# A change to a kernel

A Trainium2 kernel in raw Bass. Each change is traced through the code before it is run; then its result is given, and at the end why.

## The inputs

From the reference program:

~~~python
kernel_name = 'mk_gnn_resnorm_d2_gnn_r32_5ffcd7'
_drawn_inputs = setup_inputs
def setup_inputs(seed: int=0):
    np.random.seed(seed)
    _w = jnp.asarray
    def _rec_inputs():
        import jax
        import jax.numpy as jnp
        _gk = jax.random.key(seed)
        x = -0.000202 + 1 * jax.random.normal(jax.random.fold_in(_gk, 1), (3125, 128), jnp.float32)
        _s = jax.random.randint(jax.random.fold_in(_gk, 2), (50000,), 0, 3125, jnp.int32)
        _d = jax.random.randint(jax.random.fold_in(_gk, 3), (50000,), 0, 3125, jnp.int32)
        _loop = jnp.arange(3125, dtype=jnp.int32)
        src = jnp.concatenate([_s, _d, _loop])
        dst = jnp.concatenate([_d, _s, _loop])
        _o = jnp.argsort(dst, stable=True)
        src = src[_o]
        dst = dst[_o]
        return (x, src, dst)
    x, src, dst = _rec_inputs()
    def _L0_gnn_setup():
        import jax, jax.numpy as jnp
        import numpy as np
        K = 3
        ALPHA = 0.5
        key = jax.random.key(seed)
        k1, k2, k3, k4 = jax.random.split(key, 4)
        N, E, D_IN, D_OUT = (50000, 20000, 128, 128)
        h = jax.random.normal(k1, (N, D_IN), dtype=jnp.float32)
        W = jax.random.normal(k2, (D_OUT, D_IN), dtype=jnp.float32) * (1.0 / np.sqrt(D_IN))
        src = jax.random.randint(k3, (E,), 0, N, dtype=jnp.int64)
        dst = jax.random.randint(k4, (E,), 0, N, dtype=jnp.int64)
        return {'h': h, 'W': W, 'src': src, 'dst': dst}
    _L0_gnn_all = _L0_gnn_setup()
    _L0_gnn_in = {k: v for k, v in _L0_gnn_all.items() if k in ('W',)}
    del _L0_gnn_all
    def _L1_gnn_setup():
        import jax, jax.numpy as jnp
        import numpy as np
        N_NODES = 50000
        N_EDGES = 25000
        H = 128
        LN_EPS = 1e-05
        key = jax.random.key(seed)
        ks = jax.random.split(key, 8)
        x = jax.random.normal(ks[0], (N_NODES, H), dtype=jnp.float32)
        edge_index = jax.random.randint(ks[1], (2, N_EDGES), 0, N_NODES, dtype=jnp.int64)
        W1 = jax.random.normal(ks[2], (2 * H, H), dtype=jnp.float32) * 0.02
        b1 = jnp.zeros((H,), dtype=jnp.float32)
        W2 = jax.random.normal(ks[3], (H, 1), dtype=jnp.float32) * 0.02
        b2 = jnp.zeros((1,), dtype=jnp.float32)
        gamma = jnp.ones((H,), dtype=jnp.float32)
        beta = jnp.zeros((H,), dtype=jnp.float32)
        return {'x': x, 'edge_index': edge_index, 'W1': W1, 'b1': b1, 'W2': W2, 'b2': b2, 'gamma': gamma, 'beta': beta}
    _L1_gnn_all = _L1_gnn_setup()
    _L1_gnn_in = {k: v for k, v in _L1_gnn_all.items() if k in ('W1', 'b1', 'W2', 'b2', 'gamma', 'beta')}
    del _L1_gnn_all
    return {'x': x, 'src': src, 'dst': dst, 'L0_gnn_W': _L0_gnn_in['W'], 'L1_gnn_W1': _L1_gnn_in['W1'], 'L1_gnn_b1': _L1_gnn_in['b1'], 'L1_gnn_W2': _L1_gnn_in['W2'], 'L1_gnn_b2': _L1_gnn_in['b2'], 'L1_gnn_gamma': _L1_gnn_in['gamma'], 'L1_gnn_beta': _L1_gnn_in['beta']}
def setup_inputs(seed=0):
    import zlib
    import numpy as np
    out = dict(_drawn_inputs(seed))
    spreads = {'L1_gnn_b1': (0.0, 0.8), 'L1_gnn_gamma': (1.0, 0.2), 'L1_gnn_beta': (0.0, 0.1)}
    factors = {'L1_gnn_W1': 5.882, 'L1_gnn_W2': 5.657}
    for name, (base, spread) in spreads.items():
        noise = np.random.default_rng([zlib.crc32(name.encode()), seed]).standard_normal(out[name].shape)
        drawn = base * np.exp(spread * noise) if base else spread * noise
        out[name] = jnp.asarray(drawn.astype(out[name].dtype))
    for name, factor in factors.items():
        out[name] = (out[name] * factor).astype(out[name].dtype)
    return out
~~~

## The kernel

This version passes the check below. Parts that the changes do not touch are left out, as marked.

~~~python
import concourse.bass as bass
from concourse import mybir
from contextlib import ExitStack
def gnn_kernel(nc, x, src, dst, w0, w1, b1, w2, b2, gamma, beta, out):
    f32, i32 = mybir.dt.float32, mybir.dt.int32
    f16, f8 = mybir.dt.float16, mybir.dt.float8e4
    ALU, ACT = mybir.AluOpType, mybir.ActivationFunctionType
    ET = mybir.EngineType
    P = 128
    N, D = x.shape
    E = src.shape[0]
    NB = -(-N // P)
    NPAD = NB * P
    JW = 20
    CODES = NB * JW
    TPB = 4
    BPS = 4
    TPS = TPB * BPS
    BE = TPB * P
    SB = -(-E // (TPS * P))
    T = SB * TPS
    NBAT = SB * BPS
    TILES = -(-E // P)
    BATCHES = -(-TILES // TPB)
    TB = -(-T // P)
# ... lines 26 to 50 stand in the diff
            return ctx.enter_context(nc.sbuf_tensor(name, shape, dt))
        def sem(name):
            return ctx.enter_context(nc.semaphore(name))
        bank = [ctx.enter_context(nc.psum_tensor(f"bank{i}", [P, 512], f32)) for i in range(8)]
        src_table = nc.dram_tensor("src_table", (NPAD, 2 * D), f32, kind="Internal").ap()
        tgt_table = nc.dram_tensor("tgt_table", (NPAD, D), f32, kind="Internal").ap()
        xs = sb("xs", [P, NB, D], f32)
        hx_words = sb("hx", [P, max(NB * D, 3 * TB * P)], f32)
        hx = hx_words[:, 0:NB * D].rearrange("p (b k) -> p b k", k=D)
        ys_words = sb("ys", [P, max(NB * D, 2 * TB * P)], f32)
        ys = ys_words[:, 0:NB * D].rearrange("p (b k) -> p b k", k=D)
        UW = 2 * D + 2
        u0_words, u1_words = (sb(f"U{k}", [P, max(NB * UW // 2, 2 * TB * P)], f32) for k in range(2))
        U = [u[:, 0:NB * UW // 2].bitcast(f16).rearrange("p (b k) -> p b k", k=UW)
             for u in (u0_words, u1_words)]
        u8 = mybir.dt.uint8
        region = sb("region", [P, max(NB * NPAD // 4, 2 * TPS * 2 * D + 8192)], f32)
        count = region[:, 0:NB * NPAD // 4].bitcast(f8).rearrange("p (h d) -> p h d", h=NB)
        count_bytes = region[:, 0:NB * NPAD // 4].bitcast(u8).rearrange("p (h d) -> p h d", h=NB)
        def carve(block, taken, sizes, dt=f32):
            words = 1
            for n in sizes:
                words *= n
            view = block[:, taken[0]:taken[0] + words]
            taken[0] += words
            view = view.bitcast(dt) if dt != f32 else view
            if len(sizes) == 1:
                return view
            if len(sizes) == 2:
                return view.rearrange("p (a b) -> p a b", b=sizes[1])
            return view.rearrange("p (a b c) -> p a b c", b=sizes[1], c=sizes[2])
        aggT = sb("aggT", [P, max(NPAD, TB * P)], f32)
        taken = [0]
        G = carve(region, taken, [2 * TPS, 2 * D])
# ... lines 85 to 92 left out
        taken = [0]
# ... lines 94 to 102 left out
        rows = carve(ys_words, [0], [2, TB, P], i32)
# ... lines 104 to 126 stand in the diff
        eps = sb("eps", [P, 1], f32)
        w0s = sb("w0s", [P, D], f32)
        w0T = sb("w0T", [P, D], f32)
        w1s = sb("w1s", [P, 2, D], f32)
# ... lines 131 to 139 stand in the diff
        nout = sb("nout", [P, NB], f32)
# ... lines 141 to 161 left out
        fmv = [[sb(f"fmv{r}{i}", [P, GROUP, 2], f32) for i in range(2)] for r in range(2)]
# ... lines 163 to 172 stand in the diff
        verdict = sb("verdict", [P, 2], f32)
# ... lines 174 to 182 left out
        consts_set = sem("consts_set")
        count_zeroed = sem("count_zeroed")
        rowf_ready = sem("rowf_ready")
        colf_psum = sem("colf_psum")
# ... lines 187 to 210 stand in the diff
        hop_drained = sem("hop_drained")
# ... lines 212 to 269 left out
        def chained(eng, name, before, length):
            done = [0]
            def link(ins=None):
                if ins is None:
                    assert done[0] == length, (name, done[0])
                    return
                done[0] += 1
# ... lines 277 to 285 stand in the diff
            for n in range(first, first + peeled):
                body(n, n % 2)
            if end - first > peeled:
# ... lines 289 to 294 stand in the diff
        def blk(a, b):
            return a[:, bass.ds(b, 1), :].rearrange("p o k -> p (o k)")
        def is_static(n):
            return isinstance(n, int)
# ... lines 299 to 310 left out
        def where_needed(eng):
            eng.wait_ge(flag_ready, 1)
# ... lines 313 to 315 left out
        GROUPS = [(g, min(g + GROUP, NB)) for g in range(0, NB, GROUP)]
# ... lines 317 to 320 left out
        def _(sp):
# ... lines 322 to 395 left out
            with where_needed(sp):
# ... lines 397 to 399 left out
                def general_tables(b):
                    sp.wait_ge(s_rows_ready, b + 1)
                    hold(sp, b)
                    here = bass.ds(b * P, P)
                    sp.dma_start(src_table[here, 0:D], Ps[0][:, :]).then_inc(s_rows_tabled, 16)
                    sp.dma_start(src_table[here, D:2 * D], t1[0][:, :]).then_inc(s_rows_tabled, 16)
                    sp.dma_start(tgt_table[here, :], Qs[0][:, :]).then_inc(s_rows_tabled, 16)
                over_blocks(sp, general_tables)
                def general_store(b):
# ... lines 409 to 411 left out
                    sp.dma_start(out[bass.ds(b * P, size), :], res[0][0:size, 0, :]).then_inc(s_stored, 16)
# ... lines 413 to 415 left out
        def _(g):
            nc.gpsimd.memset(rows[:, 0, E // (P * P):TB, :], NPAD).then_inc(pads_set, 1)
            nc.gpsimd.memset(rows[:, 1, E // (P * P):TB, :], N).then_inc(pads_set, 1)
            nc.gpsimd.memset(xs[:, NB - 1, :], 0.0).then_inc(pads_set, 1)
            nc.gpsimd.memset(ident[:, :], 0.0).then_inc(ident_zero, 1)
            nc.gpsimd.iota(iota[:, :], pattern=[[1, 512]], base=0, channel_multiplier=0,
                           allow_small_or_imprecise_dtypes=True)
# ... lines 423 to 428 stand in the diff
            g.wait_ge(ident_zero, 1)
            nc.gpsimd.affine_select(out=ident[:, :], in_=ident[:, :], compare_op=ALU.not_equal, fill=1.0,
# ... lines 431 to 456 stand in the diff
                  .then_inc(hx_ready, 1)
# ... lines 458 to 485 left out
            with where_needed(g):
# ... lines 487 to 489 left out
                for k in (HOP1, HOP2, HOP3, ATTENTION):
# ... lines 491 to 494 left out
                    def general_gather(t):
                        g.wait_ge(s_tile_done, k * TILES + t)
# ... lines 497 to 499 left out
                        g.wait_ge(s_listed, (k - HOP1) * TILES + t + 1)
                        hold(g, t)
                        table, width = (tgt_table, D) if k < ATTENTION else (src_table, 2 * D)
# ... lines 503 to 511 left out
                    over_tiles(g, general_gather)
# ... lines 513 to 519 stand in the diff
            nc.vector.tensor_single_scalar(ints[:, 0, :], r[:, 0, :], 7, ALU.logical_shift_right)
# ... lines 521 to 528 stand in the diff
            link(z)
# ... lines 530 to 606 stand in the diff
                dve.wait_ge(stored[0], stores(0, len(GROUPS)))
# ... lines 608 to 615 left out
                for k in PASSES:
                    def tile(t):
                        if not (k == 0 and is_static(t) and t == 0):
                            dve.wait_ge(s_tile_done, k * TILES + t)
# ... lines 620 to 691 left out
            def normalise(link, roots, to):
# ... lines 693 to 695 left out
                nc.vector.tensor_copy(mv[:, 2:3], mv[:, 1:2]).then_inc(s_root_asked, 1)
# ... lines 697 to 703 stand in the diff
            link(nc.vector.tensor_scalar(su[:, :], nout[:, :], USCALE, None, ALU.mult))
# ... lines 705 to 711 stand in the diff
                nc.vector.tensor_tensor(hx[:, b0:b_end, :], xs[:, b0:b_end, :],
                                        su[:, b0:b_end].unsqueeze(2).broadcast_to([P, b_end - b0, D]), ALU.mult)\
# ... lines 714 to 717 left out
            def scaled_sums(k, b, p, factor, plus, link):
# ... lines 719 to 721 left out
                nc.vector.scalar_tensor_tensor(
                    out=t2[p][:, :], in0=ps[:, 0:D], scalar=factor, in1=t1[p][:, :], op0=ALU.mult,
                    op1=ALU.add).then_inc(hop_drained, 1)
# ... lines 725 to 770 left out
            def hop2(c, p):
# ... lines 772 to 785 left out
                if normed:
# ... lines 787 to 794 left out
                    nc.vector.tensor_scalar(blk(ys, norm), v[:, :], mv[:, 0:1], mv[:, 3:4], ALU.subtract,
                                            ALU.mult).then_inc(y_ready, 1)
                    dve.wait_ge(y_ready, norm + 1)
            dve.wait_ge(w_loaded, 16 * 7)
            in_pairs(dve, hop0, 0, NB, 3)
# ... lines 800 to 809 stand in the diff
                                        place[q * QR:(q + 1) * QR, 0:1], float(-q * QR), ALU.add, ALU.add)
            in_pairs(dve, hop2, 0, NB, 5)
            for c in range(NB, NB + 3):
                hop2(c, c % 2)
            def scores(n, p, q):
# ... lines 815 to 818 left out
                nc.vector.tensor_tensor(
                    S[q % 2][:, 0:m, :], bank[q % 2][:, 0:m * P].rearrange("p (t k) -> p t k", t=m),
                    G[:, p * TPS + q * TPB:p * TPS + q * TPB + m, 0:D], ALU.add).then_inc(s_done, 1)
# ... lines 822 to 837 left out
            def add_sums(b, q, first_target):
# ... lines 839 to 843 left out
                at = aggT[:, bass.ds(first_target, JW)]
                nc.vector.tensor_tensor(at, bank[2 + q % 2][:, 0:JW], at, ALU.add).then_inc(agg_added, 1)
            def attend(n, p):
                begin = is_static(n) and n == 0
                first = load_four(ET.DVE, base[2], n, N)
                dve.wait_ge(win_loaded[p], 16 * BPS * (n - p) + 32 * batches_in(n))
                if not (is_static(n) and n < 2):
                    dve.wait_ge(s_psum, (n - 1) * BPS)
                nc.vector.tensor_scalar(ohT[p][:, :], dstb[p][:, :], rowid[:, bass.ds(n, 1)], None,
                                        ALU.is_equal).then_inc(ohT_ready, 1)
# ... lines 854 to 859 left out
                for q in range(batches_in(n)):
                    scores(n, p, q)
                    if not (begin and q == 0):
                        weigh(*((n, p, q - 1) if q else (n - 1, 1 - p, BPS - 1)))
# ... lines 864 to 870 stand in the diff
                    beyond[:, :].rearrange("p (b t) -> p b t", t=TPB), jT[:, :].rearrange("p (b t) -> p b t", t=TPB),
# ... lines 872 to 877 stand in the diff
                nc.vector.memset(largest[:, NB - 1:NB], 1.0)
                link(nc.vector.tensor_reduce(largest[:, 0:NB - 1], xs[:, 0:NB - 1, :], AX.X, ALU.max,
                                             apply_absolute_value=True))
                left = N - (NB - 1) * P
                link(nc.vector.tensor_reduce(largest[0:left, NB - 1:NB], xs[0:left, NB - 1, :], AX.X, ALU.max,
# ... lines 883 to 888 stand in the diff
                link(nc.vector.tensor_reduce(verdict[:, 0:1], excess[:, :], AX.X, ALU.max))
                link(nc.vector.tensor_scalar(verdict[:, 0:1], verdict[:, 0:1], 0.0, None, ALU.is_gt))
                nc.vector.tensor_copy(verdict_sums[:, :], verdict[:, :]).then_inc(verdict_ready, 1)
            def attend_and_more(n, p):
# ... lines 893 to 895 left out
                if is_static(n) and n == 4:
                    dve.wait_ge(verdict_ready, 1)
                    nc.vector.tensor_tensor(y_beta[:, :, :], ys[:, :, :],
# ... lines 899 to 905 stand in the diff
# ... lines 906 to 932 left out
            for step in range(len(GROUPS) + 2):
# ... lines 934 to 949 left out
                if 0 <= g < len(GROUPS):
                    b0, b_end = GROUPS[g]
# ... lines 952 to 960 left out
        def _(pe):
            pe.wait_ge(rowf_ready, 1)
            pe.wait_ge(consts_set, 1)
            def onto_partitions(a):
                for h, (k0, k1) in enumerate(HALVES):
                    for k in range(k0, k1):
                        z = nc.tensor.transpose(bank[2 * a + h][:, (k - k0) * P:(k - k0 + 1) * P],
                                                rowf[:, a, k * P:(k + 1) * P], ident[:, :])
                    z.then_inc(colf_psum, 1)
# ... lines 970 to 999 stand in the diff
                if step == 0:
# ... lines 1001 to 1003 left out
                    nc.tensor.transpose(bank[4][:, 0:P], t2[p][:, :], ident[:, :]).then_inc(x3T_psum, 1)
# ... lines 1005 to 1010 left out
                elif step == 2:
# ... lines 1012 to 1014 left out
                    nc.tensor.transpose(bank[7][:, 0:P], ys[:, b, :], ident[:, :]).then_inc(yT_psum, 1)
# ... lines 1016 to 1126 left out
        def _(act):
            def from_psum(a, nth):
                for h, (k0, k1) in enumerate(HALVES):
                    act.wait_ge(colf_psum, nth * len(HALVES) + h + 1)
                    if a == 2:
                        nc.scalar.copy(colf[:, k0 * P:k1 * P], bank[2 * a + h][:, 0:(k1 - k0) * P])\
# ... lines 1133 to 1225 stand in the diff
                    act.wait_ge(u_ready, NB + b - 1)
# ... lines 1227 to 1229 left out
                nc.scalar.sqrt(irt[:, bass.ds(b, 1)], bank[p][:, 2 * D:2 * D + 1]).then_inc(inroot_ready, 1)
            in_pairs(act, first_sums, 0, NB, 3)
            def node(c, p):
                if not (is_static(c) and c < 2):
# ... lines 1234 to 1237 left out
                    nc.scalar.copy(yT[:, :], bank[7][:, 0:P]).then_inc(yT_ready, 1)
# ... lines 1239 to 1339 left out
~~~

## The check

Each version is built for the chip and then run in the instruction-level simulator with its race detector on. The run must end, and the outputs must be finite and agree with the reference within bounds. A version can fail by a data race, a semaphore race, a deadlock, NaN or inf, wrong values, a read of memory that it has not written, or a refusal by the build. The simulator fills memory that was never written with NaN and refuses most reads of bytes that still belong to an earlier tile. The race detector takes semaphore waits and drains, with what follows from them, as order. Queue order serves between TensorE's matmuls and transposes, except in the row-tile case below; on another engine it does not order a compute instruction's write after an earlier compute instruction's read, whatever the distance. It also counts as data races, when nothing orders them, two engines on one PSUM bank and 32-partition quadrant, reads included; two matmuls from different row tiles of one tiling mode into one bank and quadrant; and two Pool instructions in which different Q7 cores both read or both write the same 16 partitions, the cores being counted from each operand's start partition. A wait on an engine's compute instruction covers its earlier compute instructions. Most reads of SBUF or PSUM bytes last written under another tensor's name are refused, padding included.

## Change 1, to the kernel above

~~~diff
--- before.py
+++ after.py
@@ -26,25 +26,23 @@
     QR = P // BPS
     LN_EPS = 1e-5
     USCALE = 32.0
-    NM = 8
     ROUND_UP = 1.0308
     DEGREE_LIMIT = 63.0
     X_MAX, X_MIN = 16.0, 1.0 / 16
     GROUP = 4
     assert D == P and CODES <= 512 and NB % 2 == 1 and SB % 2 == 1 and N + QR <= NPAD and SB >= 9
-    MAKER = "GGAGGAGGAGGADGAG"
-    LOTS = ((2, 5, 8), (11, 14))
-    assert len(MAKER) == TPS and all(MAKER[i] == "A" for lot in LOTS for i in lot)
+    TW = 7
+    GT = 2 * TPB
+    OFF_MAX = JW - TW
+    AWAY = 64.0
+    MW = NB * TW
+    assert TPS == 2 * GT and NB * TW + TW <= 2048 and 2 * NB <= AWAY and BATCHES % BPS == 2
     def tiles_in(n):
         return min(TPS, TILES - n * TPS) if isinstance(n, int) else TPS
     def tiles_of(b):
         return min(TPB, TILES - b * TPB) if isinstance(b, int) else TPB
     def batches_in(n):
         return min(BPS, BATCHES - n * BPS) if isinstance(n, int) else BPS
-    def made(n, i):
-        if MAKER[i] == "A":
-            return n * len(LOTS) + [i in lot for lot in LOTS].index(True) + 1
-        return n * MAKER.count(MAKER[i]) + MAKER[:i + 1].count(MAKER[i])
     ctx = ExitStack()
     with ctx:
         def sb(name, shape, dt):
@@ -104,23 +102,25 @@
         ints = carve(u1_words, [0], [2, TB * P], i32)
         rowf = carve(hx_words, [0], [3, TB * P])
         colf = carve(aggT, [0], [TB * P])
-        meta = sb("meta", [P, SB, 3, TPS], f32)
-        CODE, LOW, HIGH = range(3)
+        tbase = carve(u1_words, [0], [T])
+        offs = carve(u1_words, [T], [T])
+        apart = carve(u0_words, [0], [NBAT])
+        within = carve(u0_words, [NBAT], [T])
+        code = sb("code", [P, T], f16)
+        low = sb("low", [P, T], f16)
+        high = sb("high", [P, T], f16)
+        pass_on = sb("pass_on", [P, NBAT], f16)
+        offi = sb("offi", [1, T], i32)
         jT = sb("jT", [P, T], f32)
         idx = sb("idx", [P, T], i32)
         basebc = sb("basebc", [P, NBAT], f32)
         base = {k: sb(f"base{k}", [1, NBAT + 4], i32) for k in (0, 2)}
         rowid = sb("rowid", [P, SB], f32)
-        shared_at = sb("shared_at", [1, NBAT + 4], i32)
-        shared_is = sb("shared_is", [P, NBAT + 1], f32)
         step_f = sb("step_f", [P, NBAT], f32)
-        column = sb("column", [P, NB, 1], f32)
-        now = [sb(f"now{i}", [P, 3, TPS], f32) for i in range(2)]
-        now_g = [sb(f"now_g{i}", [P, TPS], f32) for i in range(2)]
-        now_a = [sb(f"now_a{i}", [P, TPS], f32) for i in range(2)]
-        away = sb("away", [P, 3, P], f16)
         one = sb("one", [P, 1], f32)
         iota = sb("iota", [P, 512], f16)
+        twice = sb("twice", [P, MW, 2], f16)
+        zeros = sb("zeros", [P, P], f16)
         ident = sb("ident", [P, P], f32)
         ones = sb("ones", [1, P], f32)
         place = sb("place", [P, 1], f32)
@@ -131,9 +131,10 @@
         vec = sb("vec", [P, 4, D], f32)
         B1, W2, GAMMA, BETA = range(4)
         b2s = sb("b2s", [P, 1], f32)
-        M = [sb(f"M{i}", [P, CODES], f16) for i in range(NM)]
-        L = sb("L", [P, TPS, P], f16)
-        H = [sb(f"H{i}", [P, NM, NB], f16) for i in range(TPS // NM)]
+        M = [sb(f"M{i}", [P, GT // 2, MW, 2], f16) for i in range(2)]
+        L = [sb(f"L{i}", [P, GT // 2, P, 2], f16) for i in range(2)]
+        H = [sb(f"H{i}", [P, GT // 2, NB, 2], f16) for i in range(2)]
+        K = [sb(f"K{i}", [P, NB, 2], f16) for i in range(2)]
         stage = [sb(f"stage{i}", [P, NB, JW], f8) for i in range(BPS)]
         deg = sb("deg", [P, NB], f32)
         rt = sb("rt", [P, NB], f32)
@@ -163,10 +164,11 @@
         fsd = [[sb(f"fsd{r}{i}", [P, GROUP], f32) for i in range(2)] for r in range(2)]
         frs = [[sb(f"frs{r}{i}", [P, GROUP], f32) for i in range(2)] for r in range(2)]
         fms = [[sb(f"fms{r}{i}", [P, GROUP], f32) for i in range(2)] for r in range(2)]
-        excess = sb("excess", [P, 5], f32)
+        excess = sb("excess", [P, 7], f32)
         taken = [0]
         widest = carve(hx_words, taken, [NBAT])
         beyond = carve(hx_words, taken, [T])
+        aside = carve(hx_words, taken, [T])
         y_beta = hx
         idxf = carve(hx_words, [0], [T])
         largest = sb("largest", [P, NB], f32)
@@ -187,24 +189,20 @@
         colf_ready = sem("colf_ready")
         w0T_psum = sem("w0T_psum")
         base_psum = sem("base_psum")
-        base_copied = sem("base_copied")
         base_ready = sem("base_ready")
-        now_ready = sem("now_ready")
+        tbase_ready = sem("tbase_ready")
+        low_ready = sem("low_ready")
         code_ready = sem("code_ready")
-        low_ready = {maker: sem(f"low_ready_{maker}") for maker in "DGA"}
-        now_g_ready = sem("now_g_ready")
-        now_a_ready = sem("now_a_ready")
-        away_ready = sem("away_ready")
-        hi_ready = sem("hi_ready")
-        tile_done = sem("tile_done")
-        carried = sem("carried")
-        column_read = sem("column_read")
+        high_ready = sem("high_ready")
+        pass_ready = sem("pass_ready")
+        group_done = sem("group_done")
+        batch_done = sem("batch_done")
         staged = sem("staged")
         count_copied = sem("count_copied")
         outdeg_ready = sem("outdeg_ready")
         outroot_ready = sem("outroot_ready")
         scaled = sem("scaled")
-        high_ready = sem("high_ready")
+        upper_ready = sem("upper_ready")
         hx_ready = sem("hx_ready")
         u_ready = sem("u_ready")
         hop_psum = sem("hop_psum")
@@ -277,9 +275,9 @@
                 ins.then_inc(chain[name], 1)
                 eng.wait_ge(chain[name], before + done[0])
             return link
-        def load_four(engine, table, n, most):
+        def load_four(engine, table, n, most, four=BPS):
             _, vals = nc.values_load_multi_w_load_instructions(
-                table[0:1, bass.ds(n * BPS, BPS)], engines=[engine], min_val=0, max_val=most,
+                table[0:1, bass.ds(n * four, four)], engines=[engine], min_val=0, max_val=most,
                 skip_runtime_bounds_check_because="targets lie in 0..N-1, padding is N, places are clamped")
             return vals
         def in_pairs(eng, body, first, end, peeled=1):
@@ -289,6 +287,11 @@
                 with eng.Fori(first + peeled, end - 1, 2) as i:
                     body(i, 1)
                     body(i + 1, 0)
+        def over_supers(eng, body):
+            body(0)
+            with eng.Fori(1, SB - 1, 1) as n:
+                body(n)
+            body(SB - 1)
         def hold(eng, n):
             if not is_static(n):
                 eng.nop(nofuse=True)
@@ -423,6 +426,9 @@
             nc.gpsimd.memset(ones[:, :], 1.0)
             nc.gpsimd.memset(eps[:, :], LN_EPS)
             nc.gpsimd.memset(one[:, :], 1.0)
+            nc.gpsimd.memset(zeros[:, :], 0.0)
+            nc.gpsimd.iota(twice[:, :, :], pattern=[[1, MW], [0, 2]], base=0, channel_multiplier=0,
+                           allow_small_or_imprecise_dtypes=True)
             nc.gpsimd.iota(place[:, :], pattern=[[0, 1]], base=0, channel_multiplier=1,
                            allow_small_or_imprecise_dtypes=True)
             nc.gpsimd.memset(U[0][:, :, 2 * D:2 * D + 2], 1.0)
@@ -431,26 +437,18 @@
                                     base=0, pattern=[[-1, P]], channel_multiplier=1).then_inc(consts_set, 1)
             nc.gpsimd.memset(region[:, ZEROED:NB * NPAD // 4], 0.0).then_inc(count_zeroed, 1)
             g.wait_ge(base_ready, 1)
-            def take(n, p):
-                nc.gpsimd.tensor_copy(now_g[p][:, :], meta[:, bass.ds(n, 1), LOW, :].rearrange(
-                    "p o t -> p (o t)")).then_inc(now_g_ready, 1)
-            take(0, 0)
-            def lows(n, p):
-                g.wait_ge(now_g_ready, n + 1)
-                mine = [i for i in range(tiles_in(n)) if MAKER[i] == "G"]
-                for i in mine:
-                    if not (is_static(n) and n == 0):
-                        g.wait_ge(tile_done, n * TPS + i - TPS + 1)
-                        hold(g, n)
-                    nc.gpsimd.tensor_scalar(L[:, i, :], iota[:, 0:P], now_g[p][:, i:i + 1], None,
-                                            ALU.is_equal).then_inc(low_ready["G"], 1)
-                    if i == mine[len(mine) // 2] and not (is_static(n) and n == SB - 1):
-                        if not (is_static(n) and n == 0):
-                            g.wait_ge(low_ready["G"], n * MAKER.count("G"))
-                        take(n + 1, 1 - p)
-            in_pairs(g, lows, 0, SB - 2)
-            lows(SB - 2, 1)
-            lows(SB - 1, 0)
+            g.wait_ge(count_zeroed, 2)
+            def windows(n):
+                first = load_four(ET.Pool, base[0], n, N)
+                for q in range(batches_in(n)):
+                    b = n * BPS + q
+                    g.wait_ge(staged, b + 1)
+                    if not (is_static(b) and b == 0):
+                        g.wait_ge(count_copied, b)
+                    hold(g, n)
+                    nc.gpsimd.tensor_copy(count_bytes[:, :, bass.ds(first[q], JW)],
+                                          stage[q][:, :, :].bitcast(u8)).then_inc(count_copied, 1)
+            over_supers(g, windows)
             for b0, b_end in GROUPS:
                 g.wait_ge(u_ready, b_end)
                 nc.gpsimd.tensor_scalar(hx[:, b0:b_end, :], hx[:, b0:b_end, :], 0.5, None, ALU.mult)\
@@ -513,7 +511,7 @@
         @block.vector
         def _(dve):
             nc.vector.memset(region[:, 0:ZEROED], 0.0).then_inc(count_zeroed, 1)
-            link = chained(dve, "prep", 0, 6)
+            link = chained(dve, "prep", 0, 8)
             dve.wait_ge(pads_set, 2)
             dve.wait_ge(idx_loaded, 16 * 2 * (bool(E // (P * P)) + bool((E % (P * P)) // P) + bool(E % P)))
             r = rows[:, :, :, :].rearrange("p a b i -> p a (b i)")
@@ -521,8 +519,6 @@
             nc.vector.tensor_copy(rowf[:, 2, :], r[:, 1, :])
             link(nc.vector.tensor_single_scalar(ints[:, 1, :], r[:, 0, :], P - 1, ALU.bitwise_and))
             nc.vector.tensor_copy(rowf[:, 0:2, :], ints[:, :, :]).then_inc(rowf_ready, 1)
-            nc.vector.memset(shared_at[0:1, :], 0)
-            nc.vector.memset(shared_is[:, :], 0.0)
             for k in base:
                 nc.vector.memset(base[k][0:1, 0:4], 0)
                 z = nc.vector.memset(base[k][0:1, NBAT:NBAT + 4], 0)
@@ -530,77 +526,44 @@
             dve.wait_ge(colf_ready, len(HALVES))
             for k in base:
                 nc.vector.tensor_copy(base[k][0:1, k:NBAT + k], colf[0:1, 0:T:TPB])
-            dve.wait_ge(base_copied, 1)
-            link(nc.vector.tensor_tensor(
-                jT[:, :].rearrange("p (b t) -> p b t", t=TPB), colf[:, 0:T].rearrange("p (b t) -> p b t", t=TPB),
-                basebc[:, :].unsqueeze(2).broadcast_to([P, NBAT, TPB]), ALU.subtract))
-            link(nc.vector.tensor_tensor(step_f[:, 1:NBAT], basebc[:, 1:NBAT], basebc[:, 0:NBAT - 1],
-                                         ALU.subtract))
-            nc.vector.tensor_scalar(shared_is[:, 1:NBAT], step_f[:, 1:NBAT], float(JW - 1), None, ALU.is_le)
-            nc.vector.tensor_scalar(shared_at[0:1, 1:NBAT], step_f[0:1, 1:NBAT], float(JW - 1), 0.0,
-                                    ALU.min, ALU.max)
+            dve.wait_ge(tbase_ready, 2)
+            def by_batch(a):
+                return a[:, 0:T].rearrange("p (b t) -> p b t", t=TPB)
+            link(nc.vector.tensor_copy(basebc[:, :], tbase[:, 0:T:TPB]))
+            base_of = basebc[:, :].unsqueeze(2).broadcast_to([P, NBAT, TPB])
+            nc.vector.tensor_tensor(by_batch(jT), by_batch(colf), base_of, ALU.subtract)
+            nc.vector.tensor_tensor(apart[:, 0:NBAT - 1], colf[:, TPB - 1:T - TPB:TPB], basebc[:, 1:NBAT],
+                                    ALU.not_equal)
+            nc.vector.memset(apart[:, NBAT - 1:NBAT], 1.0)
+            link(nc.vector.tensor_tensor(by_batch(offs), by_batch(tbase), base_of, ALU.subtract))
+            nc.vector.tensor_tensor(step_f[:, 1:NBAT], basebc[:, 1:NBAT], basebc[:, 0:NBAT - 1], ALU.subtract)
+            link(nc.vector.tensor_scalar_min(offs[:, :], offs[:, :], float(OFF_MAX)))
+            nc.vector.tensor_copy(offi[0:1, :], offs[0:1, :])
+            link(nc.vector.tensor_tensor(within[:, :], jT[:, :], offs[:, :], ALU.subtract))
             dve.wait_ge(colf_ready, 3 * len(HALVES))
             nc.vector.scalar_tensor_tensor(
-                out=meta[:, :, CODE, :], in0=meta[:, :, HIGH, :], scalar=float(JW),
-                in1=jT[:, :].rearrange("p (s t) -> p s t", t=TPS), op0=ALU.mult, op1=ALU.add)\
+                out=pass_on[:, :], in0=apart[:, :], scalar=AWAY, in1=high[:, TPB - 1:T:TPB], op0=ALU.mult, op1=ALU.add)
+            nc.vector.scalar_tensor_tensor(
+                out=code[:, :], in0=high[:, :], scalar=float(TW), in1=within[:, :], op0=ALU.mult, op1=ALU.add)\
                 .then_inc(base_ready, 1)
             dve.wait_ge(base_ready, 1)
             dve.wait_ge(consts_set, 1)
-            def read_shared(b, at, q):
-                if not (is_static(b) and b == 1):
-                    dve.wait_ge(carried, b - 1)
-                before = bank[(q - 1) % BPS][:, 0:CODES].rearrange("p (h j) -> p h j", j=JW)
-                nc.vector.tensor_scalar(column[:, :, :], before[:, :, bass.ds(at, 1)],
-                                        shared_is[:, bass.ds(b, 1)], None, ALU.mult).then_inc(column_read, 1)
-            def add_shared(b, q):
-                dve.wait_ge(tile_done, min((b + 1) * TPB, TILES) if is_static(b) else (b + 1) * TPB)
-                dve.wait_ge(column_read, b)
-                own = bank[q][:, 0:CODES].rearrange("p (h j) -> p h j", j=JW)[:, :, 0:1]
-                nc.vector.tensor_tensor(own, own, column[:, :, :], ALU.add).then_inc(carried, 1)
-            def take(n, p):
-                nc.vector.tensor_copy(now[p][:, :, :], meta[:, bass.ds(n, 1), :, :].rearrange(
-                    "p o a t -> p (o a) t")).then_inc(now_ready, 1)
-            take(0, 0)
-            def onehots(n, p):
-                at = load_four(ET.DVE, shared_at, n, JW - 1)
-                dve.wait_ge(now_ready, n + 1)
-                for i in range(tiles_in(n)):
-                    t = n * TPS + i
-                    if i % NM == 0:
-                        if not (is_static(n) and n == 0):
-                            dve.wait_ge(tile_done, t - TPS + NM)
-                        nc.vector.tensor_tensor(
-                            H[i // NM][:, :, :], iota[:, 0:NB].unsqueeze(1).broadcast_to([P, NM, NB]),
-                            now[p][:, HIGH, i:i + NM].unsqueeze(2).broadcast_to([P, NM, NB]),
-                            ALU.is_equal).then_inc(hi_ready, 1)
-                    if not (is_static(n) and t < NM):
-                        dve.wait_ge(tile_done, t - NM + 1)
-                    nc.vector.tensor_scalar(M[i % NM][:, :], iota[:, 0:CODES], now[p][:, CODE, i:i + 1], None,
-                                            ALU.is_equal).then_inc(code_ready, 1)
-                    if MAKER[i] == "D":
-                        nc.vector.tensor_scalar(L[:, i, :], iota[:, 0:P], now[p][:, LOW, i:i + 1], None,
-                                                ALU.is_equal).then_inc(low_ready["D"], 1)
-                    if i % TPB == 1 and i + 1 < tiles_in(n) and not (is_static(n) and t < 2 * TPB):
-                        add_shared(n * BPS + i // TPB - 1, (i // TPB - 1) % BPS)
-                    if i % TPB == 2 and not (is_static(n) and t < TPB):
-                        if is_static(n) and t < 2 * TPB:
-                            dve.wait_ge(tile_done, TPB)
-                        read_shared(n * BPS + i // TPB, at[i // TPB], i // TPB)
-                    if i == TPS // 2 + 1 or (i == tiles_in(n) - 1 and i < TPS // 2 + 1):
-                        if is_static(n) and n == SB - 1:
-                            continue
-                        if not (is_static(n) and n == 0):
-                            dve.wait_ge(code_ready, n * TPS)
-                            dve.wait_ge(low_ready["D"], n * MAKER.count("D"))
-                        take(n + 1, 1 - p)
-            in_pairs(dve, onehots, 0, SB - 2)
-            onehots(SB - 2, 1)
-            onehots(SB - 1, 0)
-            for b in range((TILES - 3) // TPB, BATCHES):
-                add_shared(b, b % BPS)
-                if b < BATCHES - 1:
-                    read_shared(b + 1, dve.value_load(shared_at[0:1, b + 1:b + 2], min_val=0, max_val=JW - 1),
-                                (b + 1) % BPS)
+            def one_hot(to, values, width, pairs):
+                return nc.vector.tensor_tensor(
+                    to, twice[:, 0:width, :].unsqueeze(1).broadcast_to([P, pairs, width, 2]),
+                    values.rearrange("p (a t) -> p a t", t=2).unsqueeze(2).broadcast_to([P, pairs, width, 2]),
+                    ALU.is_equal)
+            def onehots(n):
+                for h in range(tiles_in(n) // GT):
+                    if not (is_static(n) and n == 0):
+                        dve.wait_ge(group_done, 2 * n + h - 1)
+                    here = bass.ds(n * TPS + h * GT, GT)
+                    one_hot(L[h][:, :, :, :], low[:, here], P, GT // 2).then_inc(low_ready, 1)
+                    one_hot(M[h][:, :, :, :], code[:, here], MW, GT // 2).then_inc(code_ready, 1)
+                    one_hot(H[h][:, :, :, :], high[:, here], NB, GT // 2).then_inc(high_ready, 1)
+                    one_hot(K[h][:, :, :].unsqueeze(1), pass_on[:, bass.ds(n * BPS + 2 * h, 2)], NB, 1)\
+                        .then_inc(pass_ready, 1)
+            over_supers(dve, onehots)
             def general_vector(dve):
                 link = chained(dve, "s_set", 1, 10)
                 dve.wait_ge(chain["s_set"], 1)
@@ -697,7 +660,7 @@
                 dve.wait_ge(s_root_ready, roots + 1)
                 link(nc.vector.reciprocal(mv[:, 3:4], mv[:, 2:3]))
                 return nc.vector.tensor_scalar(to, v[:, :], mv[:, 0:1], mv[:, 3:4], ALU.subtract, ALU.mult)
-            dve.wait_ge(tile_done, TILES)
+            dve.wait_ge(batch_done, BATCHES)
             nc.vector.tensor_scalar_max(deg[:, :], bank[4][:, 0:NB], 1.0).then_inc(outdeg_ready, 1)
             dve.wait_ge(outroot_ready, 1)
             link(nc.vector.reciprocal(nout[:, :], rt[:, :]))
@@ -705,7 +668,7 @@
             dve.wait_ge(x_loaded, 32)
             def low_part(g):
                 b0, b_end = GROUPS[g]
-                dve.wait_ge(high_ready, g + 1)
+                dve.wait_ge(upper_ready, g + 1)
                 nc.vector.tensor_tensor(U[0][:, b0:b_end, D:2 * D], hx[:, b0:b_end, :], U[0][:, b0:b_end, 0:D],
                                         ALU.subtract).then_inc(u_ready, b_end - b0)
             for g, (b0, b_end) in enumerate(GROUPS):
@@ -800,10 +763,9 @@
             hop0(NB, NB % 2)
             in_pairs(dve, hop1, 0, NB)
             dve.wait_ge(u_ready, 3 * NB)
-            link = chained(dve, "prep", 6, 1)
+            link = chained(dve, "prep", 8, 1)
             link(nc.vector.scalar_tensor_tensor(
-                out=idxf[:, :].rearrange("p (s t) -> p s t", t=TPS), in0=meta[:, :, HIGH, :], scalar=float(P),
-                in1=meta[:, :, LOW, :], op0=ALU.mult, op1=ALU.add))
+                out=idxf[:, :], in0=high[:, :], scalar=float(P), in1=low[:, :], op0=ALU.mult, op1=ALU.add))
             nc.vector.tensor_scalar_min(idx[:, :], idxf[:, :], float(NPAD - 1)).then_inc(idx_ready, 1)
             for q in range(BPS):
                 nc.vector.tensor_scalar(rowid[q * QR:(q + 1) * QR, :], basebc[q * QR:(q + 1) * QR, q:NBAT:BPS],
@@ -864,7 +826,7 @@
                     if not (begin and q < 2):
                         add_sums(n * BPS + q - 2, q, first[q])
             def judge_input():
-                link = chained(dve, "verdict", 0, 8)
+                link = chained(dve, "verdict", 0, 9)
                 nc.vector.memset(widest[:, NBAT - 1:NBAT], float(JW - 1))
                 link(nc.vector.tensor_scalar_min(widest[:, 0:NBAT - 1], step_f[:, 1:NBAT], float(JW - 1)))
                 link(nc.vector.tensor_tensor(
@@ -872,6 +834,10 @@
                     widest[:, :].unsqueeze(2).broadcast_to([P, NBAT, TPB]), ALU.subtract))
                 AX = mybir.AxisListType
                 nc.vector.tensor_reduce(excess[:, 0:1], beyond[:, :], AX.X, ALU.max)
+                link(nc.vector.scalar_tensor_tensor(
+                    out=aside[:, :], in0=high[:, :], scalar=-float(TW), in1=code[:, :], op0=ALU.mult, op1=ALU.add))
+                nc.vector.tensor_reduce(excess[:, 5:6], aside[:, :], AX.X, ALU.max)
+                nc.vector.tensor_reduce(excess[:, 6:7], aside[:, :], AX.X, ALU.min, negate=True)
                 nc.vector.tensor_reduce(excess[:, 1:2], jT[:, :], AX.X, ALU.min, negate=True)
                 nc.vector.tensor_reduce(excess[:, 2:3], indeg[:, :], AX.X, ALU.max)
                 nc.vector.tensor_reduce(verdict[:, 1:2], indeg[:, :], AX.X, ALU.add)
@@ -883,6 +849,7 @@
                                              apply_absolute_value=True))
                 nc.vector.tensor_reduce(excess[:, 3:4], largest[:, :], AX.X, ALU.max)
                 link(nc.vector.tensor_reduce(excess[:, 4:5], largest[:, :], AX.X, ALU.min, negate=True))
+                nc.vector.tensor_scalar(excess[:, 5:6], excess[:, 5:6], float(TW - 1), None, ALU.subtract)
                 nc.vector.tensor_scalar(excess[:, 2:3], excess[:, 2:3], DEGREE_LIMIT, None, ALU.subtract)
                 nc.vector.tensor_scalar(excess[:, 3:4], excess[:, 3:4], X_MAX, None, ALU.subtract)
                 link(nc.vector.tensor_scalar(excess[:, 4:5], excess[:, 4:5], X_MIN, None, ALU.add))
@@ -899,7 +866,7 @@
                                             vec[:, BETA:BETA + 1, :].broadcast_to([P, NB, D]), ALU.add)
             in_pairs(dve, attend_and_more, 0, SB - 2, 5)
             dve.wait_ge(verdict_psum, 1)
-            link = chained(dve, "verdict", 8, 3)
+            link = chained(dve, "verdict", 9, 3)
             nc.vector.tensor_copy(flag_f[:, 0:1], bank[7][0:1, 0:1])
             link(nc.vector.tensor_scalar(flag_f[:, 1:2], bank[7][0:1, 1:2], float(E), None, ALU.not_equal))
             link(nc.vector.tensor_tensor(flag_f[:, 0:1], flag_f[:, 0:1], flag_f[:, 1:2], ALU.add))
@@ -970,30 +937,49 @@
             onto_partitions(2)
             onto_partitions(0)
             pe.wait_ge(colf_ready, len(HALVES))
-            nc.tensor.matmul(bank[6][:, 0:NBAT], ones[:, :], colf[0:1, 0:T:TPB], start=True, stop=True)\
-              .then_inc(base_psum, 1)
+            for h in range(2):
+                nc.tensor.matmul(bank[6 + h][:, 0:T // 2], ones[:, :], colf[0:1, h * (T // 2):(h + 1) * (T // 2)],
+                                 start=True, stop=True).then_inc(base_psum, 1)
             onto_partitions(1)
             pe.wait_ge(w_loaded, 16 * 7)
-            nc.tensor.transpose(bank[7][:, 0:P], w0s[:, :], ident[:, :]).then_inc(w0T_psum, 1)
             pe.wait_ge(colf_ready, 3 * len(HALVES))
-            def counts(n, p):
-                begin = is_static(n) and n == 0
-                for i in range(tiles_in(n)):
-                    t, q = n * TPS + i, i // TPB
-                    end = is_static(n) and t == TILES - 1
-                    if i % NM == 0:
-                        pe.wait_ge(hi_ready, n * (TPS // NM) + i // NM + 1)
-                    if i % TPB == 0 and not begin:
-                        pe.wait_ge(staged, n * BPS + q - BPS + 1)
-                    pe.wait_ge(code_ready, t + 1)
-                    pe.wait_ge(low_ready[MAKER[i]], made(n, i))
-                    nc.tensor.matmul(bank[q][:, 0:CODES], L[:, i, :], M[i % NM][:, :],
-                                     start=i % TPB == 0, stop=i % TPB == TPB - 1 or end)
-                    nc.tensor.matmul(bank[4][:, 0:NB], L[:, i, :], H[i // NM][:, i % NM, :],
-                                     start=begin and i == 0, stop=end).then_inc(tile_done, 1)
-            in_pairs(pe, counts, 0, SB - 2)
-            counts(SB - 2, 1)
-            counts(SB - 1, 0)
+            nc.tensor.transpose(bank[5][:, 0:P], w0s[:, :], ident[:, :]).then_inc(w0T_psum, 1)
+            pe.wait_ge(base_ready, 1)
+            def clear(q):
+                nc.tensor.matmul(bank[q][:, 0:CODES], zeros[:, :], iota[:, 0:CODES], start=True, stop=False)
+            clear(0)
+            def counts(n):
+                begin, final = is_static(n) and n == 0, is_static(n) and n == SB - 1
+                for h in range(tiles_in(n) // GT):
+                    pe.wait_ge(low_ready, 2 * n + h + 1)
+                    pe.wait_ge(code_ready, 2 * n + h + 1)
+                    pe.wait_ge(high_ready, 2 * n + h + 1)
+                    pe.wait_ge(pass_ready, 2 * n + h + 1)
+                    for c in range(2):
+                        q = 2 * h + c
+                        b = n * BPS + q
+                        end = final and q == batches_in(n) - 1
+                        at = load_four(ET.PE, offi, b, OFF_MAX, TPB)
+                        window = bank[q][:, 0:CODES].rearrange("p (h j) -> p h j", j=JW)
+                        for i in range(TPB):
+                            a, t = divmod(c * TPB + i, 2)
+                            nc.tensor.matmul(window[:, :, bass.ds(at[i], TW)], L[h][:, a, :, t], M[h][:, a, :, t],
+                                             start=False, stop=i == TPB - 1)
+                            z = nc.tensor.matmul(bank[4][:, 0:NB], L[h][:, a, :, t], H[h][:, a, :, t],
+                                                 start=begin and q == 0 and i == 0, stop=end and i == TPB - 1)
+                        z.then_inc(batch_done, 1)
+                        if end:
+                            continue
+                        q = (q + 1) % BPS
+                        if not (begin and b < BPS - 1):
+                            pe.wait_ge(staged, b - BPS + 2)
+                        clear(q)
+                        window = bank[q][:, 0:CODES].rearrange("p (h j) -> p h j", j=JW)
+                        z = nc.tensor.matmul(window[:, :, 0:1], L[h][:, GT // 4 * (c + 1) - 1, :, 1], K[h][:, :, c],
+                                             start=False, stop=False)
+                        if c == 1:
+                            z.then_inc(group_done, 1)
+            over_supers(pe, counts)
             SLOTS = ((NB // 12, 2, 3), (2 * NB // 5, 0, 1), (3 * NB // 4, 3, 3), (NB - 2, 1, 1))
             def node_step(step, b):
                 p = b % 2
@@ -1133,93 +1119,33 @@
                           .then_inc(colf_ready, 1)
                     else:
                         end = min(k1 * P, T)
-                        nc.scalar.copy(meta[:, k0 * P // TPS:end // TPS, HIGH if a == 0 else LOW, :],
-                                       bank[2 * a + h][:, 0:end - k0 * P].rearrange("p (s t) -> p s t", t=TPS))\
+                        nc.scalar.copy((high if a == 0 else low)[:, k0 * P:end], bank[2 * a + h][:, 0:end - k0 * P])\
                           .then_inc(colf_ready, 1)
             from_psum(2, 0)
-            act.wait_ge(base_psum, 1)
-            nc.scalar.copy(basebc[:, :], bank[6][:, 0:NBAT]).then_inc(base_copied, 1)
+            for h in range(2):
+                act.wait_ge(base_psum, h + 1)
+                nc.scalar.copy(tbase[:, h * (T // 2):(h + 1) * (T // 2)], bank[6 + h][:, 0:T // 2])\
+                  .then_inc(tbase_ready, 1)
             from_psum(0, 1)
             from_psum(1, 2)
             act.wait_ge(w0T_psum, 1)
-            nc.scalar.mul(w0T[:, :], bank[7][:, 0:D], 0.5)
-            act.wait_ge(base_ready, 1)
-            act.wait_ge(consts_set, 1)
-            def to_stage(b, q):
-                if is_static(b) and b == BATCHES - 1:
-                    act.wait_ge(carried, b)
-                else:
-                    act.wait_ge(column_read, b + 1)
-                if not (is_static(b) and b < BPS):
-                    act.wait_ge(count_copied, b - 3)
-                    hold(act, b)
-                nc.scalar.activation(stage[q][:, :, :],
-                                     bank[q][:, 0:CODES].rearrange("p (h j) -> p h j", j=JW),
-                                     ACT.Copy, scale=ROUND_UP, saturate=True).then_inc(staged, 1)
-            def to_window(b, q, to):
-                act.wait_ge(staged, b + 1)
-                if is_static(b) and b == 0:
-                    act.wait_ge(count_zeroed, 2)
-                else:
-                    act.wait_ge(count_copied, b)
-                nc.scalar.copy(count_bytes[:, :, bass.ds(to, JW)], stage[q][:, :, :].bitcast(u8))\
-                  .then_inc(count_copied, 1)
-            def take(n, p):
-                nc.scalar.copy(now_a[p][:, :], meta[:, bass.ds(n, 1), LOW, :].rearrange("p o t -> p (o t)"))\
-                  .then_inc(now_a_ready, 1)
-            take(0, 0)
-            def lows(n, p, k, between=None):
-                lot = [i for i in LOTS[k] if i < tiles_in(n)]
-                before = n * len(LOTS) + k
-                if lot and not (is_static(before) and before == 0):
-                    act.wait_ge(low_ready["A"], before)
-                for m, i in enumerate(lot):
-                    nc.scalar.activation(away[:, m, :], iota[:, 0:P], ACT.Square, bias=now_a[p][:, i:i + 1],
-                                         scale=-1.0).then_inc(away_ready, 1)
-                if between is not None:
-                    between()
-                if not lot:
-                    return
-                act.wait_ge(away_ready, n * MAKER.count("A") + sum(map(len, LOTS[:k])) + len(lot))
-                if not (is_static(n) and n == 0):
-                    act.wait_ge(tile_done, n * TPS + lot[-1] - TPS + 1)
-                step = LOTS[k][1] - LOTS[k][0]
-                nc.scalar.activation(L[:, lot[0]:lot[-1] + 1:step, :], away[:, 0:len(lot), :], ACT.Relu,
-                                     bias=one[:, 0:1], scale=-1.0).then_inc(low_ready["A"], 1)
-            act.wait_ge(now_a_ready, 1)
-            lows(0, 0, 0)
-            def lows_and_counts(n, p):
-                first = load_four(ET.Activation, base[2], n, N)
-                for q in range(BPS):
-                    there = q < tiles_in(n) // TPB and not (is_static(n) and n == 0 and q == 0)
-                    def windows():
-                        if there and not (is_static(n) and n == 0 and q == 1):
-                            to_window(n * BPS + q - 2, (q - 2) % BPS, first[q])
-                    if there:
-                        to_stage(n * BPS + q - 1, (q - 1) % BPS)
-                    if q == 0:
-                        lows(n, p, 1, windows)
-                        if not (is_static(n) and n == SB - 1):
-                            if not (is_static(n) and n == 0):
-                                act.wait_ge(away_ready, n * MAKER.count("A"))
-                            take(n + 1, 1 - p)
-                    elif q == 2 and not (is_static(n) and n == SB - 1):
-                        act.wait_ge(now_a_ready, n + 2)
-                        lows(n + 1, 1 - p, 0, windows)
-                    else:
-                        windows()
-            in_pairs(act, lows_and_counts, 0, SB - 2)
-            lows_and_counts(SB - 2, 1)
-            lows_and_counts(SB - 1, 0)
-            for b in range((TILES - TPB) // TPB - 1, BATCHES):
-                if b + 1 < BATCHES:
-                    to_stage(b + 1, (b + 1) % BPS)
-                to_window(b, b % BPS, act.value_load(base[2][0:1, b + 2:b + 3], min_val=0, max_val=N))
+            nc.scalar.mul(w0T[:, :], bank[5][:, 0:D], 0.5)
+            def to_stage(n):
+                for q in range(batches_in(n)):
+                    b = n * BPS + q
+                    act.wait_ge(batch_done, b + 1)
+                    if not (is_static(n) and n == 0):
+                        act.wait_ge(count_copied, b - BPS + 1)
+                    hold(act, n)
+                    nc.scalar.activation(stage[q][:, :, :],
+                                         bank[q][:, 0:CODES].rearrange("p (h j) -> p h j", j=JW),
+                                         ACT.Copy, scale=ROUND_UP, saturate=True).then_inc(staged, 1)
+            over_supers(act, to_stage)
             act.wait_ge(outdeg_ready, 1)
             nc.scalar.sqrt(rt[:, :], deg[:, :]).then_inc(outroot_ready, 1)
             for n, (b0, b_end) in enumerate(GROUPS):
                 act.wait_ge(scaled, n + 1)
-                nc.scalar.copy(U[0][:, b0:b_end, 0:D], hx[:, b0:b_end, :]).then_inc(high_ready, 1)
+                nc.scalar.copy(U[0][:, b0:b_end, 0:D], hx[:, b0:b_end, :]).then_inc(upper_ready, 1)
             def first_sums(b, p):
                 act.wait_ge(hop_psum, b + 1)
                 if not (is_static(b) and b < 2):
~~~

### Trace

1. Hunks, in diff order.
- Constants: `NM`, `MAKER`, `LOTS` and `made` go; `TW = 7`, `GT = 8`, `OFF_MAX = 13`, `AWAY`, `MW` and a new assert come.
- Buffers: `meta`, `now*`, `away`, `column` and `shared_*` go. `code`, `low`, `high`, `pass_on`, `offi`, `twice` and `zeros` come. `tbase` and `offs` are carved from `u1_words`, `apart` and `within` from `u0_words`. `M`, `L`, `H` are reshaped in pairs; `K` is new.
- `excess` is widened to 7; `aside` is carved from `hx_words`.
- Semaphores: `tile_done`, `carried`, `column_read` and others go; `group_done`, `batch_done`, `pass_ready`, `tbase_ready`, `upper_ready` come.
- `load_four` takes a width; `over_supers` runs 0, a loop over 1..SB-2, then SB-1.
- Pool: new memset and iota; `windows` replaces `lows`.
- Vector: prep chain of 8; new `onehots`.
- Vector waits: `batch_done`, `upper_ready`; idx from `high`/`low`; verdict chain of 9.
- PE: base matmuls into banks 6 and 7, w0 transpose into bank 5, `clear`, new `counts`.
- ACT: copies to `tbase`, `high`, `low`; `to_stage` alone feeds `stage`.

2. Sizes. E = 50000 + 50000 + 3125 = 103125. NB = 25, NPAD = 3200, CODES = 500. SB = ceil(103125/2048) = 51, T = 816, NBAT = 204. TILES = ceil(805.66) = 806 and BATCHES = ceil(806/4) = 202. The assert holds: 16 == 2*8, 25*7+7 = 182 <= 2048, 50 <= 64, 202 % 4 == 2. It raises nothing at build.

3. Space. Removed bytes per partition: `meta` 9792, old `M` 8000, `L` 4096, `H` 800 and about 3 KiB of smaller ones. Added: `code`/`low`/`high` 4896, `offi` 3264, `M` 5600, `L` 4096, `H` 800, `twice` 700, and about 900 more. The total shrinks. The carves fit: `offs` ends at word 1632 of at least 3225, `within` at 1020, `aside` at 204+816+816 = 1836 of at least 3200.

4. Chain lengths: do the numbers given to `chained` agree with the links? Prep links: bitwise_and, `z`, `basebc`, `offs` subtract, `offs` min, `within`, then `nout` and `su` make 8. The later link uses `chained(dve, "prep", 8, 1)`, which agrees. Verdict gains one link, the `aside` one, so 8 becomes 9, and the following chain starts at 9.

5. Prep order. `tbase` is written by ACT over words that held `ints`. The `ints` reads end in the copy that increments `rowf_ready`; PE waits for that before transposing, and ACT waits for PE's `colf_psum` and `base_psum`. `offi` is written by VectorE before the `base_ready` increment, and PE has `pe.wait_ge(base_ready, 1)` ahead of its loads. That covers the register reads.

6. Does `apart`/`within` damage `U[0]`? Pool writes `nc.gpsimd.memset(U[0][:, :, 2 * D:2 * D + 2], 1.0)`, which is words 128, 257, 386 and so on of `u0_words`. `apart` covers words 0..203 and `within` 204..1019, so words 128 to 902 of that pattern (b = 0..6) are overwritten. There is no race: the memset precedes the `consts_set` increment, PE waits for `consts_set` before its transposes, and VectorE's writes follow `colf_ready`. But column 2D feeds the in-degree, `bank[p][:, 2 * D:2 * D + 1]`. Whether an unseen line sets the ones again cannot be told. This stays a possible wrong value.

7. Steady trips of the counting pipeline. For a loop index n, `tiles_in(n)` returns TPS = 16, so `tiles_in(n) // GT` = 2 and h takes 0 and 1. At n = 0, VectorE makes groups 0 and 1 with no wait; `low_ready`, `code_ready`, `high_ready`, `pass_ready` reach 2. PE waits for `2 * n + h + 1`, so 1 then 2. Each h does two batches, raising `batch_done` to 4, and `group_done` goes to 2.
At n = 1, h = 0 VectorE waits `group_done >= 1`, which is group 0's release of `L[0]`, `M[0]`, `H[0]` and `K[0]`; the increment sits on the carry matmul, the last reader. At n = 20, h = 1 it waits 40, which PE supplies by finishing super 19.

8. Banks 0..3 in steady state. PE at batch b clears bank (b+1) % 4 after `staged >= b - 2`, which means batch b-3, the same bank, has been read by ACT. ACT reads after `batch_done >= b + 1`; that increment is on the last matmul of batch b. ACT's stage reuse waits `count_copied >= b - 3`, and Pool's `windows` waits `staged >= b + 1`. No cycle: PE's wait on `staged` and ACT's on `count_copied` are for older batches, and the waits on the same batch run only forward, ACT on PE and Pool on ACT. `clear` starts the bank with `start=True`, so per the Trainium skill's PSUM page the bank's bits are cleared and then set over all 500 columns, and later `start=False` matmuls add.

9. The last trip, n = SB-1 = 50, called as a plain int by `body(SB - 1)`. Question: does every engine agree on what it holds? `tiles_in(50) = min(16, 806 - 800) = 6`. `batches_in(50) = min(4, 202 - 200) = 2`. VectorE's `for h in range(tiles_in(n) // GT)` is range(6 // 8) = range(0): no group is made. PE's `counts` uses the same expression, so range(0): no matmul, no `batch_done`, and `end` is never true.

10. The consumers count differently. ACT's `for q in range(batches_in(n))` runs q = 0, b = 200 and executes `act.wait_ge(batch_done, b + 1)`, that is 201. The only increment is `z.then_inc(batch_done, 1)` in `counts`, once per c: 50 supers (0..49) times 4 = 200. So 201 is never reached. Pool's `windows(50)` waits `staged >= 201`, which ACT would have supplied. VectorE, with no group to make, goes on to `dve.wait_ge(batch_done, BATCHES)`, 202, and stops there. PE has no printed increment of `batch_done` after `counts`, and its later hops depend on values VectorE makes only after that wait.

11. Could the six tiles be covered elsewhere? The old code had an explicit tail, `for b in range((TILES - 3) // TPB, BATCHES)`; the diff removes it along with ACT's tail loop. Nothing printed replaces either. Batches 200 and 201 (tiles 800..805) are simply not counted.

12. Remaining new operands. The dynamic PSUM output `window[:, :, bass.ds(at[i], TW)]` has 25*7 = 175 columns, equal to `MW`; it stays within the row because `offs` is clamped to 13 and 13+7 = 20. The output is 3-D against a flat 175 moving operand; the element counts agree, and the Trainium skill does not say that shapes must match. Pool's byte copy is SBUF to SBUF and touches no PSUM. The values in `twice` reach 174, exact in f16.

13. Weighing. The overlap of `apart`/`within` with the ones column could give wrong values, but only after the counts finish. The shortfall of `batch_done` at 200 against waits for 201 and 202 holds on every schedule and comes earlier, with no build refusal found before it. The forecast is that ACT, Pool and VectorE stop for ever in or just after the last super.

Verdict before the run: it deadlocks (chance of passing: 3 in 100).

### Result

The version deadlocked.

~~~text
DeadlockException: Deadlock detected!
simulate(): machine quiescent with 8 timeline(s) still parked — deadlock:
  The program has branches, so an instruction said to be still to come may never run.
  Core 0: DVE is stuck at I-1382 (TensorScalarPtr, kernel.py:664): batch_done (Sem120) is 200 and must be >= 202. Everything found on this core that adds to it has run; PE I-3925 (Matmult, kernel.py:968) is the last in program order.
  Core 0: ACT is stuck at I-7208 (EventSemaphore, just before kernel.py:1140): batch_done (Sem120) is 200 and must be >= 201. Everything found on this core that adds to it has run; PE I-3925 (Matmult, kernel.py:968) is the last in program order.
  Core 0: SP is stuck at I-70 (DMACopy, kernel.py:354): y_ready (Sem137) is 0 and must be >= 1. DVE I-1690 (TensorScalarPtr, kernel.py:758) would add 1, but comes 138 instructions after I-1382, where DVE is stuck; 6 more instructions would add to it.
  Core 0: PE is stuck at I-3932 (EventSemaphore, just before kernel.py:1018): count_copied (Sem122) is 200 and must be >= 202. PL I-664 (TensorCopy, kernel.py:449) would add 1, but comes 2 instructions after I-663, where PL is stuck; 1 more instruction would add to it.
  Core 0: PL is stuck at I-663 (EventSemaphore, just before kernel.py:449): staged (Sem121) is 200 and must be >= 201. ACT I-7209 (Activation, kernel.py:1140) would add 1, but comes 1 instruction after I-7208, where ACT is stuck; 1 more instruction would add to it.
~~~

## Trying a fix

Steps 9 and 10: DVE waits at `batch_done` 202 and ACT at 201, both against 200; PL's `staged` and PE's `count_copied` waits follow. Both group loops need batches 200 and 201. Step 6's overlap, likely harmful, is mended too, by carving `apart` and `within` behind `offs`.

~~~diff
--- before.py
+++ after.py
@@ -105,6 +105,6 @@
         tbase = carve(u1_words, [0], [T])
         offs = carve(u1_words, [T], [T])
-        apart = carve(u0_words, [0], [NBAT])
-        within = carve(u0_words, [NBAT], [T])
+        apart = carve(u1_words, [2 * T], [NBAT])
+        within = carve(u1_words, [2 * T + NBAT], [T])
         code = sb("code", [P, T], f16)
         low = sb("low", [P, T], f16)
@@ -555,5 +555,5 @@
                     ALU.is_equal)
             def onehots(n):
-                for h in range(tiles_in(n) // GT):
+                for h in range(batches_in(n) // 2):
                     if not (is_static(n) and n == 0):
                         dve.wait_ge(group_done, 2 * n + h - 1)
@@ -951,5 +951,5 @@
             def counts(n):
                 begin, final = is_static(n) and n == 0, is_static(n) and n == SB - 1
-                for h in range(tiles_in(n) // GT):
+                for h in range(batches_in(n) // 2):
                     pe.wait_ge(low_ready, 2 * n + h + 1)
                     pe.wait_ge(code_ready, 2 * n + h + 1)
~~~

At n = 50 both engines now take one group, two batches, so `batch_done` reaches 202. Its eight tiles include padding tiles 806 and 807, whose `high` of 25 matches no column; `T` is 816, so the slice fits. VectorE waits for `group_done` 99, below the 100 supplied. The moved carves end at word 2652 of at least 3225 and spare the ones in `U[0]`. A left-out user of `u1_words`, or a fault after the counts, remains the risk. Chance of passing: 84 in 100.

The patched version passed the check.

The run confirms that both group loops take batches 200 and 201 and that every wait is met; the patched version was not run on a chip. The patch cures the deadlock and gives up no part of the change. Moving `apart` and `within` rests on left-out lines, where the ones might be set again; no run tested that hunk alone, so harm from the overlap is not proven.

## Why change 1 failed

The rule comes from the code: producer and consumer must count the same batches. On the partial last super, a floor division by `GT` on VectorE and PE stood beside the rounded-up `batches_in(n)` on ACT and Pool. The kernel before the change looped `for i in range(tiles_in(n))`, which took all six tiles.

A chip would hang too: the Trainium skill's page on debugging hangs names unsatisfiable semaphore waits as a cause.

The trace in hindsight. Steps 9 and 10 decided it. Recounted sizes, chain lengths (8 and 9), the bank rotation and the ones columns hit (b = 0 to 6) hold.

Step 10 is incomplete on PE: the message shows it parked before any dependence on what VectorE makes after its stop, in a wait in left-out lines. Step 11 cites an old VectorE tail loop that only carried columns; the six tiles came from the per-tile loops. Its sentence "Nothing printed replaces either." is false: ACT's `to_stage` and Pool's `windows` take over ACT's tail through `batches_in(n)`, and the carry matmul in `counts` takes over the carrying of columns.

Step 6 rested on left-out lines, and no run settles it: the failing version stopped first, and the patched version no longer has the overlap.

To carry over. When a loop over tiles is regrouped, evaluate each engine's trip count for the partial last trip: a floor division of the tile count on the producers beside a rounded-up batch count on the consumers leaves increments missing wherever the remaining tiles are not a whole number of groups.
